# A change to a kernel

A Trainium2 kernel in raw Bass. Each change is traced through the code before it is run; then its result is given, and at the end why.

## The inputs

From the reference program:

~~~python
kernel_name = 'mk_gnn_resnorm_d1_gnn_r32_53ad30'
_drawn_inputs = setup_inputs
def setup_inputs(seed: int=0):
    np.random.seed(seed)
    _w = jnp.asarray
    def _rec_inputs():
        import jax
        import jax.numpy as jnp
        _gk = jax.random.key(seed)
        x = -0.0005121 + 1.001 * jax.random.normal(jax.random.fold_in(_gk, 1), (3125, 64), jnp.float32)
        _s = jax.random.randint(jax.random.fold_in(_gk, 2), (25000,), 0, 3125, jnp.int32)
        _d = jax.random.randint(jax.random.fold_in(_gk, 3), (25000,), 0, 3125, jnp.int32)
        _loop = jnp.arange(3125, dtype=jnp.int32)
        src = jnp.concatenate([_s, _d, _loop])
        dst = jnp.concatenate([_d, _s, _loop])
        _o = jnp.argsort(dst, stable=True)
        src = src[_o]
        dst = dst[_o]
        edge_weight1 = 0.000614103 + 0.999867 * jax.random.normal(jax.random.fold_in(_gk, 12), (53125, 1), jnp.float32)
        return (x, src, dst, edge_weight1)
    x, src, dst, edge_weight1 = _rec_inputs()
    def _L0_gnn_setup():
        import jax, jax.numpy as jnp
        import numpy as np
        N_NODES = 50000
        N_EDGES = 25000
        IN_C, HID_C, OUT_C = (64, 128, 64)
        def _mp_layer(x, src, dst, edge_attr, W, b):
            n = x.shape[0]
            loops = jnp.arange(n, dtype=src.dtype)
            src2 = jnp.concatenate([src, loops])
            dst2 = jnp.concatenate([dst, loops])
            ea2 = jnp.concatenate([edge_attr, jnp.zeros((n, edge_attr.shape[1]), dtype=edge_attr.dtype)], axis=0)
            x_i = x[dst2]
            x_j = x[src2]
            msg = jnp.concatenate([x_i, x_j, ea2], axis=1) @ W + b
            agg = jax.ops.segment_sum(msg, dst2, num_segments=n)
            return jax.nn.relu(agg)
        key = jax.random.key(seed)
        k = jax.random.split(key, 8)
        x = jax.random.normal(k[0], (N_NODES, IN_C), dtype=jnp.float32)
        edge_index = jax.random.randint(k[1], (2, N_EDGES), 0, N_NODES, dtype=jnp.int64)
        edge_attr = jax.random.normal(k[2], (N_EDGES, 1), dtype=jnp.float32)
        s1 = 1.0 / np.sqrt(2 * IN_C + 1)
        s2 = 1.0 / np.sqrt(2 * HID_C + 1)
        W1 = jax.random.uniform(k[3], (2 * IN_C + 1, HID_C), jnp.float32, -s1, s1)
        b1 = jax.random.uniform(k[4], (HID_C,), jnp.float32, -s1, s1)
        W2 = jax.random.uniform(k[5], (2 * HID_C + 1, OUT_C), jnp.float32, -s2, s2)
        b2 = jax.random.uniform(k[6], (OUT_C,), jnp.float32, -s2, s2)
        return {'x': x, 'edge_index': edge_index, 'edge_attr': edge_attr, 'W1': W1, 'b1': b1, 'W2': W2, 'b2': b2}
    _L0_gnn_all = _L0_gnn_setup()
    _L0_gnn_in = {k: v for k, v in _L0_gnn_all.items() if k in ('W1', 'b1', 'W2', 'b2')}
    del _L0_gnn_all
    return {'x': x, 'src': src, 'dst': dst, 'edge_weight1': edge_weight1, 'L0_gnn_W1': _L0_gnn_in['W1'], 'L0_gnn_b1': _L0_gnn_in['b1'], 'L0_gnn_W2': _L0_gnn_in['W2'], 'L0_gnn_b2': _L0_gnn_in['b2']}
def setup_inputs(seed=0):
    import zlib
    import numpy as np
    out = dict(_drawn_inputs(seed))
    spreads = {}
    factors = {}
    for name, (base, spread) in spreads.items():
        noise = np.random.default_rng([zlib.crc32(name.encode()), seed]).standard_normal(out[name].shape)
        drawn = base * np.exp(spread * noise) if base else spread * noise
        out[name] = jnp.asarray(drawn.astype(out[name].dtype))
    for name, factor in factors.items():
        out[name] = (out[name] * factor).astype(out[name].dtype)
    return out
~~~

## The kernel

This version passes the check below. Parts that the changes do not touch are left out, as marked.

~~~python
import concourse.bass as bass
from concourse import mybir
from contextlib import ExitStack
FP32 = mybir.dt.float32
BF16 = mybir.dt.bfloat16
I32 = mybir.dt.int32
FP16 = mybir.dt.float16
ALU = mybir.AluOpType
ACT = mybir.ActivationFunctionType
AX = mybir.AxisListType
N = 3125
C = 64
HID = 128
Q = 125
G = N // Q
EPS = 1e-5
SLOTS = 128
LOOPS = 5
WD = 5
K = N // WD
J = K // Q
PW = 3 * C
XC = C + 1
XW = 3 * XC
WINDOWS = G * G
SET = 8
NSETS = -(-WINDOWS // SET)
EP = 3
EPILOGUES = tuple((a, min(a + EP, G)) for a in range(0, G, EP))
LEAD = 4
KEY_BLOCK = {1: 7, 2: 19, 3: 38, 4: 48}
SUM_SET = {0: 16, 1: 24, 2: 31, 3: 45, 4: 54}
TURN = (21, 29, 35, 41, 50, 60, 69, 78, 82)
def set_size(k):
    return min(SET, WINDOWS - k * SET)
def last_set(g):
    return (g * G + G - 1) // SET
def turn_block(i):
    return TURN[i]
def last_set_block(g):
    return (g * G + G - 1) // SET
XA = 12
KB = 12
VROWS = EP * KB
VFROM = 128 - VROWS
VHALF = 64
ROUND = 12582912.0
LIFT = 64.0
CODE = 128.0
MID = N // 2
BATCHES = ((0, 6), (6, 12), (12, 16), (16, 19), (19, 22), (22, 25))
def gnn(nc, x, x_tiles, dst, edges, edge_attr, W1, b1, W2, b2, out, E):
    EC = E // Q
    BG = max(b - a for a, b in BATCHES)
    with ExitStack() as ctx:
        def sb(name, shape, dt):
            return ctx.enter_context(nc.sbuf_tensor(name, shape, dt))
        def pb(name, shape, dt):
            return ctx.enter_context(nc.psum_tensor(name, shape, dt))
        def sem(name):
            return ctx.enter_context(nc.semaphore(name))
        se_dram = nc.dram_tensor("se_scratch", [N], FP32, kind="Internal").ap()
        w1c = sb("w1c", [128, HID], FP32)
        bw = sb("bw", [128, EP, HID], BF16)
        b2w2 = sb("b2w2", [Q, 2, C], FP32)
        w2c = sb("w2c", [HID, 2 * C], FP32)
        ident = sb("ident", [128, 128], FP32)
        ident16 = sb("ident16", [128, Q], BF16)
        iota2 = sb("iota2", [128, SLOTS, 2], BF16)
        thr_neg = sb("thr_neg", [Q, J], FP32)
        x_nat = sb("x_nat", [Q, G, C], FP32)
        base = sb("base", [Q, G, C], FP32)
        se = sb("se", [Q, G], FP32)
        se_rest = sb("se_rest", [Q, G, 2], FP32)
        stats_flat = sb("stats", [Q, VFROM + G * KB], BF16)
        stats = stats_flat[:, VFROM:VFROM + G * KB].rearrange("p (g k) -> p g k", g=G)
        adj = sb("adj", [128, G * G * Q + 1], BF16)
        adj4 = adj[:, 0:G * G * Q].rearrange("p (g h e) -> p g h e", g=G, h=G)
        still = adj[:, 4 * G * Q:4 * G * Q + 512]
        assert 4 * G >= (LEAD + 3) * SET
        free = [G * G * Q]
        def tail(shape, dt):
            n = 1
            for s in shape[1:]:
                n *= s
            n *= 2 if dt in (FP32, I32) else 1
            free[0] -= n + n % 2
            ap = adj[0:shape[0], free[0] - free[0] % 2:free[0] - free[0] % 2 + n]
            free[0] -= free[0] % 2
            if dt is not BF16:
                ap = ap.bitcast(dt)
            if len(shape) == 3:
                ap = ap.rearrange("p (a b) -> p a b", a=shape[1])
            return ap
        se_w = tail([Q, J, WD], FP32)
        se_junk = tail([Q, J * WD, SLOTS], BF16)
        attrs = tail([Q, J, SLOTS], FP32)
        d_f = tail([Q, J, SLOTS], FP32)
        off_idx = tail([Q, J], I32)
        sums_group = free[0] // (G * Q)
# ... lines 101 to 121 left out
        cnt2 = tail([Q, J], FP32)
        assert free[0] // (G * Q) > 5 and sums_group > 5 * (J - 1) + 2
        keys = sb("keys", [128, WINDOWS, 2], BF16)
        keyl, keyr = keys[:, :, 0], keys[:, :, 1]
        oh = [sb(f"oh{s}", [128, SET, Q, 2], BF16) for s in range(3)]
        x3_flat = sb("x3", [Q, G * XW + 1], BF16)
        x3 = x3_flat[:, 0:G * XW].rearrange("p (g c) -> p g c", g=G)
# ... lines 129 to 131 left out
        turn = sb("turn", [128, EP * Q], FP32)
        turn_last = oh[1][:, :, :, :].rearrange("p a b c -> p (a b c)").bitcast(FP32)
        def flat(i):
            return turn_last if i == len(EPILOGUES) - 1 else turn[:, :]
        used = [0]
        def late(shape):
            n = 2
            for d in shape[1:]:
                n *= d
            ap = x3_flat[:, used[0]:used[0] + n].bitcast(FP32)
            used[0] += n
            if len(shape) == 3:
                ap = ap.rearrange("p (a b) -> p a b", a=shape[1])
            return ap
        f_o = late([Q, BG, C])
        f_p = late([Q, BG, C + 1])
# ... lines 148 to 166 left out
        def z_cols(n):
            return epb[0:Q, 0, 0:n * 2 * C].rearrange("p (m c) -> p m c", c=2 * C)
        def bank2(g):
            s = g % 6
            return pset[s // 2][:, s % 2, 0:PW] if s < 4 else acc[5 - s][:, 0:PW]
        MW = C + 2
        BANK_GROUPS = 512 // MW
        NBANK = -(-G // BANK_GROUPS)
        gz_dram = nc.dram_tensor("gz_scratch", [N, C], FP32, kind="Internal").ap()
# ... lines 176 to 183 left out
        g_idx = tail([Q, 1], I32)
        g_msg = tail([Q, MW], FP32)
        g_dst = tail([Q, 1], FP32)
        g_free = tail([1, 2], FP32)
        g_zero = tail([1, 512], FP32)
        g_sum = tail([Q, G, MW], FP32)
        g_v = tail([Q, 2], FP32)
        go = tail([Q, G, C], FP32)
        ge = tail([Q, G, C], FP32)
        gm = tail([Q, G], FP32)
        gs = tail([Q, G], FP32)
        gw = tail([Q, G], FP32)
        g_bw1 = tail([2, HID], FP32)
        g_bw2 = tail([2, C], FP32)
        g_vt = tail([2, Q], FP32)
        g_u = tail([Q, 2 * C], FP32)
        g_ut = tail([2 * C, Q], FP32)
        g_ht = tail([HID, Q], FP32)
        g_zs = tail([Q, 3 * C], FP32)
        g_t1 = tail([Q, C], FP32)
        g_acc = [pset[b // 2][:, b % 2, :] for b in range(NBANK)]
        assert free[0] >= 0
        deg_ready = sem("deg_ready")
        degs_ready = sem("degs_ready")
        flag_ready = sem("flag_ready")
        g_sems = {n: sem("g_" + n) for n in (
            "loaded", "consts", "idx_ready", "attr_ready0", "attr_ready1", "gathered0", "gathered1",
            "oh_ready0", "oh_ready1", "chunk_done0", "chunk_done1", "dst_ready", "acc_done", "sum_ready",
            "u_ready", "t_ready", "ut_ready", "h_ready", "ht_ready", "zp_ready", "zs_ready", "t1_ready",
            "base_ready", "z_stored", "fin", "fin_act", "out_stored")}
        dst_in = sem("dst_in")
        w_in = sem("w_in")
        b_in = sem("b_in")
        b2_in = sem("b2_in")
        xnat_in = [sem("xnat_in0"), sem("xnat_in1")]
        pairs_in = [sem(f"pairs_in{j}") for j in range(J)]
        attrs_in = [sem(f"attrs_in{j}") for j in range(J)]
        se_out = [sem(f"se_out{j}") for j in range(J)]
        se_in = [sem(f"se_in{j}") for j in range(J)]
        o_out = [sem("o_out0"), sem("o_out1")]
        consts = sem("consts")
        still_ready = sem("still_ready")
        pick_consts = sem("pick_consts")
        rowsf_ready = sem("rowsf_ready")
        pick_ready = sem("pick_ready")
        rows_done = sem("rows_done")
        rows_copied = sem("rows_copied")
        pickch = sem("pick_chain")
        off_ready = sem("off_ready")
        key_ready = sem("key_ready")
        dist_ready = sem("dist_ready")
        keyt_done = sem("keyt_done")
        keys_ready = sem("keys_ready")
        xs_rest = sem("xs_rest")
        xs_ready = sem("xs_ready")
        xm_ready = sem("xm_ready")
        xl_ready = sem("xl_ready")
        bp_ready = sem("bias_part_ready")
        br_ready = sem("bias_rest_ready")
        bw_in = sem("bw_in")
        sech = sem("se_chain")
        se_parts = sem("se_parts")
        se_ready = sem("se_ready")
        dch = sem("dve_chain")
        iota_ready = sem("iota_ready")
        oh_ready = sem("oh_ready")
        built = sem("built")
        evac = sem("evac")
        loops_ready = sem("loops_ready")
        zeros_ready = sem("zeros_ready")
        hi_ready = sem("hi_ready")
        rest_ready = sem("rest_ready")
        mid_ready = sem("mid_ready")
        acc_done = sem("acc_done")
        acc_read = sem("acc_read")
        u_ready = sem("u_ready")
        t_ready = sem("t_ready")
        ut_ready = sem("ut_ready")
        h_ready = sem("h_ready")
        ht_ready = sem("ht_ready")
        zp_ready = sem("zp_ready")
        z3_ready = sem("z3_ready")
        acc2_done = sem("acc2_done")
        acc2_read = sem("acc2_read")
        fch = sem("final_chain")
        fact = sem("final_act")
        at = {}
        block = ctx.enter_context(nc.Block())
        @block.gpsimd
        def _(gp):
            gp.iota(iota5, [[WD, Q]], base=0, channel_multiplier=0,
                    allow_small_or_imprecise_dtypes=True).then_inc(pick_consts, 1)
            gp.iota(block_of, [[Q * WD, J]], base=0, channel_multiplier=0,
                    allow_small_or_imprecise_dtypes=True).then_inc(pick_consts, 1)
            gp.iota(rows16[:, EC:EC + 1], [[0, 1]], base=0, channel_multiplier=1,
                    allow_small_or_imprecise_dtypes=True).then_inc(pick_consts, 1)
            gp.iota(thr_neg[:, :], [[-Q * WD, J]], base=0, channel_multiplier=-WD,
                    allow_small_or_imprecise_dtypes=True).then_inc(pick_consts, 1)
            gp.iota(thr_mid, [[Q * WD, J]], base=-MID, channel_multiplier=WD,
                    allow_small_or_imprecise_dtypes=True).then_inc(pick_consts, 1)
            gp.memset(ident[:, :], 0.0).then_inc(consts, 1)
            gp.wait_ge(consts, 1)
            gp.affine_select(out=ident[:, :], in_=ident[:, :], compare_op=ALU.not_equal, fill=1.0,
                             base=0, pattern=[[-1, 128]], channel_multiplier=1).then_inc(consts, 1)
            gp.wait_ge(consts, 2)
            gp.tensor_copy(ident16[:, :], ident[:, 0:Q]).then_inc(consts, 1)
            gp.memset(ones_f[:, :], 1.0)
            gp.iota(iota2[:, :, :], [[1, SLOTS], [0, 2]], base=int(CODE), channel_multiplier=0,
                    allow_small_or_imprecise_dtypes=True).then_inc(consts, 1)
            gp.memset(attrs[:, :, SLOTS - LOOPS:SLOTS], 0.0).then_inc(loops_ready, 1)
            gp.iota(pairs[:, :, 2 * (SLOTS - LOOPS):2 * SLOTS].rearrange("p j (e t) -> p j e t", t=2),
                    [[Q * WD, J], [1, WD], [0, 2]], base=0, channel_multiplier=WD).then_inc(loops_ready, 1)
            gp.memset(vt[:, :], 0.0).then_inc(zeros_ready, 1)
            gp.memset(bw[:, :, :], 0.0).then_inc(zeros_ready, 1)
            gp.memset(stats_flat[:, 0:VFROM], 0.0).then_inc(zeros_ready, 1)
            gp.memset(x3[:, :, C:XC], 1.0).then_inc(consts, 1)
            gp.memset(x3[:, :, XC + C:2 * XC], 0.0).then_inc(consts, 1)
            gp.memset(x3[:, :, 2 * XC + C:3 * XC], 0.0).then_inc(consts, 1)
            def gather_edges(j):
                gp.wait_ge(off_ready, j + 1)
                gp.indirect_dma_start(pairs[:, j, 0:2 * (SLOTS - LOOPS)], None, edges,
                                      bass.IndirectOffsetOnAxis(off_idx[:, j:j + 1], 0)).then_inc(pairs_in[j], 16)
            def gather_attrs(j):
                gp.indirect_dma_start(attrs[:, j, 0:SLOTS - LOOPS], None, edge_attr,
                                      bass.IndirectOffsetOnAxis(off_idx[:, j:j + 1], 0)).then_inc(attrs_in[j], 16)
            gather_edges(0)
            gather_attrs(0)
            gather_edges(1)
            gather_attrs(1)
            for j in range(2, J):
                gather_edges(j)
            for j in range(2, J):
                gather_attrs(j)
            def split_sums(j):
                s0, s1, s2 = (stats[:, 5 * j:5 * j + 5, 3 + 3 * k:6 + 3 * k] for k in range(3))
                v = se[:, 5 * j:5 * j + 5]
                r = se_rest[:, 5 * j:5 * j + 5, :]
                wide = [Q, 5, 3]
                gp.wait_ge(se_in[j], 16)
                gp.tensor_copy(s0, v.unsqueeze(2).broadcast_to(wide)).then_inc(sech, 1)
                gp.wait_ge(sech, 4 * j + 1)
                gp.tensor_tensor(r[:, :, 0], v, s0[:, :, 0], ALU.subtract).then_inc(sech, 1)
                gp.wait_ge(sech, 4 * j + 2)
                gp.tensor_copy(s1, r[:, :, 0:1].broadcast_to(wide)).then_inc(sech, 1)
                gp.wait_ge(sech, 4 * j + 3)
                gp.tensor_tensor(r[:, :, 1], r[:, :, 0], s1[:, :, 0], ALU.subtract).then_inc(sech, 1)
                gp.wait_ge(sech, 4 * j + 4)
                gp.tensor_copy(s2, r[:, :, 1:2].broadcast_to(wide)).then_inc(se_parts, 1)
            for j in range(J):
                split_sums(j)
            gp.wait_ge(flag_ready, 1)
            missed = gp.value_load(flag[0:1, 0:1], min_val=0, max_val=1)
            with gp.If(missed):
                gp.wait_ge(o_out[0], 16 * ((len(BATCHES) + 1) // 2))
                gp.wait_ge(o_out[1], 16 * (len(BATCHES) // 2))
                gp.memset(g_free[:, 0:1], 0.0).then_inc(g_sems["base_ready"], 1)
                gp.memset(g_free[:, 1:2], 0.0).then_inc(g_sems["z_stored"], 16)
                gp.memset(g_zero[:, :], 0.0).then_inc(g_sems["consts"], 1)
                gp.memset(g_msg[:, C + 1:C + 2], 1.0).then_inc(g_sems["consts"], 1)
                gp.iota(g_iota[:, :], [[1, N]], base=0, channel_multiplier=0,
                        allow_small_or_imprecise_dtypes=True).then_inc(g_sems["consts"], 1)
                gp.wait_ge(g_sems["loaded"], 16 * 6)
                for layer, table in ((0, x), (1, gz_dram)):
                    if layer:
                        gp.wait_ge(g_sems["z_stored"], 16 * (G + 1))
                    with gp.Fori(0, EC) as c:
                        gp.wait_ge(g_sems[f"chunk_done{layer}"], c + 1)
                        gp.tensor_copy(g_idx[:, :], g_edges[:, bass.ds(c, 1), 0]).then_inc(g_sems["idx_ready"], 1)
                        gp.wait_ge(g_sems["idx_ready"], c + 1 + layer * EC)
                        gp.tensor_copy(g_msg[:, C:C + 1], g_attr[:, bass.ds(c, 1)]).then_inc(g_sems[f"attr_ready{layer}"], 1)
                        gp.indirect_dma_start(g_msg[:, 0:C], None, table,
                                              bass.IndirectOffsetOnAxis(g_idx[:, 0:1], 0)).then_inc(g_sems[f"gathered{layer}"], 16)
                    if layer == 0:
                        with gp.Fori(0, G) as g:
                            gp.wait_ge(g_sems["t1_ready"], g + 1)
                            gp.tensor_tensor(base[:, bass.ds(g, 1), :], g_t1.unsqueeze(1), g_zs[:, 2 * C:3 * C].unsqueeze(1), ALU.add)\
                              .then_inc(g_sems["base_ready"], 1)
        @block.vector
        def _(dve):
            chain = [0]
            def link(ins):
                chain[0] += 1
                ins.then_inc(dch, 1)
                dve.wait_ge(dch, chain[0])
            dve.memset(still, 0.0).then_inc(still_ready, 1)
            dve.wait_ge(dst_in, 16)
            dve.wait_ge(pick_consts, 2)
            dve.tensor_tensor(edge_of, dst_rows[:, 0:2].unsqueeze(1).broadcast_to([Q, J, 2]),
                              block_of.unsqueeze(2).broadcast_to([Q, J, 2]), ALU.subtract).then_inc(pickch, 1)
            dve.wait_ge(pickch, 1)
            def pick_row(j):
                dve.tensor_scalar(past[:, j, :], iota5, edge_of[:, j, 1:2], None, ALU.is_gt).then_inc(pickch, 1)
                dve.wait_ge(pickch, j + 2)
                dve.scalar_tensor_tensor(out=pick[:, j, :], in0=iota5, scalar=edge_of[:, j, 0:1],
                                         in1=past[:, j, :], op0=ALU.is_gt, op1=ALU.subtract).then_inc(pick_ready, 1)
            def row_bank(j):
                return pset[j // 2][0:Q, j % 2, :] if j < 4 else epb[0:Q, 0, :]
            def offset(j):
                if j == 0:
                    dve.wait_ge(rows_done, 1)
                    row = row_bank(0)
                else:
                    dve.wait_ge(rows_copied, j)
                    row = row16[:, j, :]
                link(dve.tensor_scalar(junk[:, j, :], row[:, 0:EC], thr_mid[:, j:j + 1], None, ALU.is_lt, ALU.add,
                                       accum_out=cnt2[:, j:j + 1]))
                dve.scalar_tensor_tensor(out=off_idx[:, j:j + 1], in0=row[:, EC:EC + 1], scalar=float(EC),
                                         in1=cnt2[:, j:j + 1], op0=ALU.mult, op1=ALU.add).then_inc(off_ready, 1)
            pick_row(0)
            pick_row(1)
            dve.wait_ge(pick_consts, 5)
            offset(0)
            for j in range(2, J):
                pick_row(j)
            for j in range(1, J):
                offset(j)
            def key_distances(j):
                dve.wait_ge(pairs_in[j], 16)
                dve.wait_ge(loops_ready, 2)
                dve.tensor_scalar(d_f[:, j, :], pairs[:, j, 1::2], thr_neg[:, j:j + 1], None, ALU.add)
                link(dve.tensor_scalar(q_f[:, j, :], pairs[:, j, 0::2], -float(Q // 2), 1.0 / Q, ALU.add, ALU.mult))
            def key_tiles(j):
                link(dve.tensor_scalar(hi_f[:, j, :], q_f[:, j, :], ROUND, LIFT - ROUND, ALU.add, ALU.add))
            def key_sums(j):
                link(dve.scalar_tensor_tensor(out=m_f[:, j, :], in0=d_f[:, j, :], scalar=1.0 / WD, in1=hi_f[:, j, :],
                                              op0=ALU.mult, op1=ALU.add))
                dve.tensor_tensor(lo_f[:, j, :], q_f[:, j, :], hi_f[:, j, :], ALU.subtract)
                dve.scalar_tensor_tensor(out=key_f[:, j, :], in0=d_f[:, j, :], scalar=float(WD - 1), in1=m_f[:, j, :],
                                         op0=ALU.is_le, op1=ALU.mult).then_inc(key_ready, 1)
            def attr_sums(j, r0, r1):
                dve.wait_ge(attrs_in[j], 16)
                for r in range(r0, r1):
                    dve.scalar_tensor_tensor(out=se_junk[:, j * WD + r, :], in0=d_f[:, j, :], scalar=float(r),
                                             in1=attrs[:, j, :], op0=ALU.is_equal, op1=ALU.mult,
                                             accum_out=se_w[:, j, r:r + 1]).then_inc(se_ready, 1)
            def onehots(k):
                n = set_size(k)
                if k >= 3:
                    dve.wait_ge(built, k - 2)
                dve.tensor_tensor(
                    out=oh[k % 3][:, 0:n, :, :],
                    in0=iota_p.unsqueeze(1).broadcast_to([128, n, Q, 2]),
                    in1=keys[:, k * SET:k * SET + n, :].unsqueeze(2).broadcast_to([128, n, Q, 2]),
                    op=ALU.is_equal).then_inc(oh_ready, 1)
            def rest_of_x(i, a, b):
                dve.wait_ge(xs_ready, i + 1)
                dve.tensor_tensor(x_rest[:, a:b, :], x_nat[:, a:b, :], x3[:, a:b, 0:C], ALU.subtract).then_inc(xs_rest, 1)
            def low_of_x(i, a, b):
                dve.wait_ge(xm_ready, i + 1)
                dve.tensor_tensor(x3[:, a:b, 2 * XC:2 * XC + C], x_rest[:, a:b, :], x3[:, a:b, XC:XC + C], ALU.subtract)\
                   .then_inc(xl_ready, 1)
            def bias_rest(k):
                before = brows[VHALF:128, :] if k == 0 else brest[VHALF:128, k - 1, :]
                dve.wait_ge(bp_ready, k + 1)
                dve.tensor_tensor(brest[VHALF:128, k, :], before, bpart[VHALF:128, k, :], ALU.subtract).then_inc(br_ready, 1)
            def reduce_sums(g):
                i, m = divmod(g, EP)
                dve.wait_ge(acc_done, g + 1)
                if i >= 2 and m == 0:
                    dve.wait_ge(t_ready, i - 1)
                dve.tensor_reduce(u[i % 2][:, m, C:2 * C + 1], acc[g % 2][0:Q, 0:XW].rearrange("p (t c) -> p c t", t=3), AX.X, ALU.add)\
                   .then_inc(acc_read, 1)
            def z_rest(i):
                a, b = EPILOGUES[i]
                n = b - a
                dve.wait_ge(hi_ready, i + 1)
                dve.tensor_tensor(u[i % 2][:, 0:n, 0:C], z_cols(n)[:, :, 0:C], z3[:, a:b, 0:C], ALU.subtract)\
                   .then_inc(rest_ready, 1)
            def z_low(i):
                a, b = EPILOGUES[i]
                dve.wait_ge(mid_ready, i + 1)
                dve.tensor_tensor(z3[:, a:b, 2 * C:3 * C], u[i % 2][:, 0:b - a, 0:C], z3[:, a:b, C:2 * C], ALU.subtract)\
                   .then_inc(z3_ready, 1)
            key_distances(0)
            key_tiles(0)
            key_sums(0)
            rest_of_x(0, 0, XA)
            bias_rest(0)
            dve.wait_ge(consts, 7)
            dve.tensor_copy(iota_bank[:, 0:Q], iota2[:, 0:Q, :].rearrange("p q t -> p (q t)").bitcast(FP32)).then_inc(iota_ready, 1)
            dve.wait_ge(iota_ready, 1)
            dve.wait_ge(keys_ready, 1)
            onehots(0)
            onehots(1)
            onehots(2)
            onehots(3)
            low_of_x(0, 0, XA)
            onehots(4)
            rest_of_x(1, XA, G)
            for k in range(5, NSETS):
                for j in range(1, J):
                    if k * SET <= j * Q < (k + 1) * SET:
                        dve.wait_ge(keys_ready, j + 1)
                onehots(k)
                if k == 6:
                    low_of_x(1, XA, G)
                if k == 9:
                    bias_rest(1)
                for j in range(1, J):
                    if k == KEY_BLOCK[j] + 2:
                        dve.wait_ge(dist_ready, j)
                        key_tiles(j)
                    if k == KEY_BLOCK[j] + 3:
# ... lines 487 to 502 left out
            def fpost(ins):
                fc[0] += 1
                ins.then_inc(fch, 1)
            def flink(ins):
                fpost(ins)
                dve.wait_ge(fch, fc[0])
            def base_of(a, b):
                def over(t):
                    return t.unsqueeze(2).broadcast_to([Q, b - a, C])
                def along(k):
                    return b2w2[:, k:k + 1, :].broadcast_to([Q, b - a, C])
                late_part = f_t[:, 0:b - a, :]
                dve.tensor_tensor(base[:, a:b, :], base[:, a:b, :], along(0), ALU.add)
                flink(dve.tensor_tensor(late_part, over(se[:, a:b]), along(1), ALU.mult))
                flink(dve.tensor_tensor(base[:, a:b, :], base[:, a:b, :], over(stats[:, a:b, 0]), ALU.mult))
                flink(dve.tensor_tensor(base[:, a:b, :], base[:, a:b, :], late_part, ALU.add))
# ... lines 519 to 530 left out
            for i, (a, b) in enumerate(BATCHES):
# ... lines 532 to 559 left out
                at["variance", i] = fc[0]
                fpost(dve.tensor_scalar(ve, var, EPS, None, ALU.add))
                dve.wait_ge(fact, na + 2)
                flink(dve.tensor_tensor(c, mean, log, ALU.subtract))
# ... lines 564 to 577 left out
                if i == 1:
                    dve.wait_ge(degs_ready, 1)
                    dve.tensor_scalar(flag[:, :], epb[0:1, 0, 0:1], float(E + N), None, ALU.not_equal)\
                       .then_inc(flag_ready, 1)
            dve.wait_ge(flag_ready, 1)
            missed = dve.value_load(flag[0:1, 0:1], min_val=0, max_val=1)
            with dve.If(missed):
# ... lines 585 to 587 left out
                def link(ins):
                    chain[0] += 1
                    ins.then_inc(g_sems["fin"], 1)
                    dve.wait_ge(g_sems["fin"], chain[0])
                dve.wait_ge(g_sems["consts"], 3)
                dve.wait_ge(g_sems["loaded"], 16 * 6)
                for layer in range(2):
                    with dve.Fori(0, EC) as c:
                        dve.wait_ge(g_sems[f"chunk_done{layer}"], c + 1)
                        dve.tensor_copy(g_dst[:, :], g_edges[:, bass.ds(c, 1), 1]).then_inc(g_sems["dst_ready"], 1)
                        dve.wait_ge(g_sems["dst_ready"], c + 1 + layer * EC)
                        dve.tensor_scalar(g_onehot[:, :], g_iota[:, :], g_dst[:, 0:1], None, ALU.is_equal)\
                           .then_inc(g_sems[f"oh_ready{layer}"], 1)
                    dve.wait_ge(g_sems["acc_done"], layer + 1)
# ... lines 602 to 607 left out
                    if layer == 0:
                        with dve.Fori(0, G) as g:
                            dve.wait_ge(g_sems["base_ready"], g + 1)
                            dve.tensor_scalar(g_v[:, 0:1], g_sum[:, bass.ds(g, 1), C + 1], 1.0, None, ALU.add)\
                               .then_inc(g_sems["u_ready"], 1)
                            dve.tensor_copy(g_v[:, 1:2], g_sum[:, bass.ds(g, 1), C])
                            dve.tensor_tensor(g_u[:, C:2 * C].unsqueeze(1), g_sum[:, bass.ds(g, 1), 0:C],
                                              x_nat[:, bass.ds(g, 1), :], ALU.add)
                            dve.wait_ge(g_sems["u_ready"], 2 * g + 1)
                            dve.tensor_scalar(g_u[:, 0:C].unsqueeze(1), x_nat[:, bass.ds(g, 1), :], g_v[:, 0:1], None, ALU.mult)\
                               .then_inc(g_sems["u_ready"], 1)
                            dve.wait_ge(g_sems["zs_ready"], g + 1)
# ... lines 620 to 623 left out
                link(dve.tensor_tensor(go[:, :, :], g_sum[:, :, 0:C], base[:, :, :], ALU.add))
                link(dve.tensor_scalar(go[:, :, :], go[:, :, :], 0.0, None, ALU.max))
                link(dve.tensor_reduce(gm[:, :], go[:, :, :], AX.X, ALU.max))
                link(dve.tensor_tensor(go[:, :, :], go[:, :, :], bc(gm), ALU.subtract))
# ... lines 628 to 632 left out
                link(dve.tensor_reduce(gm[:, :], go[:, :, :], AX.X, ALU.add))
                link(dve.tensor_scalar(gm[:, :], gm[:, :], 1.0 / C, None, ALU.mult))
                link(dve.tensor_tensor(go[:, :, :], go[:, :, :], bc(gm), ALU.subtract))
                dve.wait_ge(g_sems["fin_act"], 3)
# ... lines 637 to 641 left out
        def _(act):
# ... lines 643 to 645 left out
            def copy_row(j):
                act.wait_ge(rows_done, j + 1)
                row = pset[j // 2][0:Q, j % 2, :] if j < 4 else epb[0:Q, 0, :]
                act.activation(row16[:, j, :], row[:, 0:EC + 1], ACT.Copy).then_inc(rows_copied, 1)
            for j in range(1, J):
                copy_row(j)
            def cast_bias(k):
                if k == 0:
                    act.wait_ge(b_in, 16 * 2 * EP)
                else:
                    act.wait_ge(br_ready, k)
                act.activation(bpart[VHALF:128, k, :], brows[VHALF:128, :] if k == 0 else brest[VHALF:128, k - 1, :], ACT.Copy).then_inc(bp_ready, 1)
            def cast_x(i, a, b):
                act.wait_ge(xnat_in[i], 16)
                act.activation(x3[:, a:b, 0:C], x_nat[:, a:b, :], ACT.Copy).then_inc(xs_ready, 1)
            def cast_middle_x(i, a, b):
                act.wait_ge(xs_rest, i + 1)
                act.activation(x3[:, a:b, XC:XC + C], x_rest[:, a:b, :], ACT.Copy).then_inc(xm_ready, 1)
            cast_bias(0)
            cast_x(0, 0, XA)
            def copy_keys(bank, j):
                act.wait_ge(keyt_done, j + 1)
                act.activation(keyl[:, j * Q:(j + 1) * Q], bank[:, 0:Q], ACT.Copy, scale=float(Q),
                               bias=float(Q // 2) + Q * LIFT + CODE)
                act.activation(keyr[:, j * Q:(j + 1) * Q], bank[:, Q:2 * Q], ACT.Copy, scale=float(WD),
                               bias=CODE - WD * LIFT).then_inc(keys_ready, 1)
            copy_keys(acc[0][:, 0:2 * Q], 0)
            cast_middle_x(0, 0, XA)
            def distances(j):
                act.wait_ge(pairs_in[j], 16)
                act.wait_ge(loops_ready, 2)
                act.wait_ge(pick_consts, 4)
                act.activation(d_f[:, j, :], pairs[:, j, 1::2], ACT.Identity, bias=thr_neg[:, j:j + 1])
                act.activation(q_f[:, j, :], pairs[:, j, 0::2], ACT.Copy, scale=1.0 / Q, bias=-float(Q // 2) / Q)\
                   .then_inc(dist_ready, 1)
            def evacuate(k):
                w, end = k * SET, k * SET + set_size(k)
                if w <= sums_group * G < end:
                    for j in range(J):
                        act.wait_ge(se_out[j], 16)
                if w <= 6 * G < end:
                    act.wait_ge(bw_in, 16 * 3 * EP)
                act.wait_ge(built, k + 1)
                rows = pset[k % 2][0:Q, :, :].rearrange("p b (w c) -> p (b w) c", c=128)
                while w < end:
                    g, i = divmod(w, G)
                    n = min(end - w, G - i)
                    ins = act.activation(adj4[0:Q, g, :, i * WD:(i + n) * WD].rearrange("p h (w e) -> p h w e", e=WD),
                                         rows[:, w - k * SET:w - k * SET + n, 0:WD * G].rearrange("p w (h e) -> p h w e", h=G),
                                         ACT.Copy)
                    w += n
                ins.then_inc(evac, 1)
            def scale_x(i):
                a, b = EPILOGUES[i]
                for s in xnat_in:
                    act.wait_ge(s, 16)
                act.wait_ge(acc_read, b)
                if i >= 2:
                    act.wait_ge(z3_ready, i - 1)
                act.activation(stats[:, a:b, 0:3], u[i % 2][:, 0:b - a, 2 * C:2 * C + 1].broadcast_to([Q, b - a, 3]), ACT.Copy)
                for m in range(b - a):
                    ins = act.activation(u[i % 2][:, m, 0:C], x_nat[:, a + m, :], ACT.Copy, scale=u[i % 2][:, m, 2 * C:2 * C + 1])
                ins.then_inc(u_ready, 1)
            def copy_turned(i):
                n = (EPILOGUES[i][1] - EPILOGUES[i][0]) * Q
                act.wait_ge(t_ready, i + 1)
                if i == 0:
                    act.wait_ge(zeros_ready, 2)
                act.activation(flat(i)[:, 0:n], epb[:, 0, 0:n], ACT.Copy)
                act.activation(vt[VHALF:128, :], epb[VHALF:128, 0, EP * Q:(EP + 1) * Q], ACT.Copy).then_inc(ut_ready, 1)
            def copy_hidden(i):
                n = (EPILOGUES[i][1] - EPILOGUES[i][0]) * Q
                act.wait_ge(h_ready, i + 1)
                act.activation(flat(i)[:, 0:n], epb[:, 0, 0:n], ACT.Relu).then_inc(ht_ready, 1)
            def cast_high(i):
                a, b = EPILOGUES[i]
                act.wait_ge(zp_ready, i + 1)
                act.activation(base[:, a:b, :], z_cols(b - a)[:, :, C:2 * C], ACT.Copy)
                act.activation(z3[:, a:b, 0:C], z_cols(b - a)[:, :, 0:C], ACT.Copy).then_inc(hi_ready, 1)
            def cast_middle(i):
                a, b = EPILOGUES[i]
                act.wait_ge(rest_ready, i + 1)
                act.activation(z3[:, a:b, C:2 * C], u[i % 2][:, 0:b - a, 0:C], ACT.Copy).then_inc(mid_ready, 1)
# ... lines 729 to 731 left out
            for k in range(2, LEAD):
                evacuate(k)
            for b in range(NSETS):
                if b + LEAD < NSETS:
                    evacuate(b + LEAD)
                if b == 0:
# ... lines 738 to 763 left out
            copy_turned(last)
            cast_middle(last - 1)
            copy_hidden(last)
            cast_high(last)
            cast_middle(last)
            na = 0
            for i, (a, b) in enumerate(BATCHES):
                n = b - a
                act.wait_ge(fch, at["shifted", i])
                act.activation(f_e[:, 0:n, :], f_o[:, 0:n, :], ACT.Exp).then_inc(fact, 1)
                act.wait_ge(fch, at["sums", i])
                act.activation(f_l[:, 0:n], f_s[:, 0:n], ACT.Ln).then_inc(fact, 1)
                act.wait_ge(fch, at["variance", i])
                act.activation(f_g[:, 0:n], f_mv[:, 0:n, 1], ACT.Ln, bias=EPS).then_inc(fact, 1)
                act.wait_ge(fact, na + 3)
                act.activation(f_y[:, 0:n], f_g[:, 0:n], ACT.Exp, scale=-0.5).then_inc(fact, 1)
                na += 4
            act.wait_ge(flag_ready, 1)
            missed = act.value_load(flag[0:1, 0:1], min_val=0, max_val=1)
            with act.If(missed):
                act.wait_ge(o_out[0], 16 * ((len(BATCHES) + 1) // 2))
                act.wait_ge(o_out[1], 16 * (len(BATCHES) // 2))
                with act.Fori(0, G) as g:
                    act.wait_ge(g_sems["t_ready"], g + 1)
                    act.activation(g_ut, epb[:, 0, 0:Q], ACT.Copy)
                    act.activation(g_vt, epb[0:2, 0, Q:2 * Q], ACT.Copy).then_inc(g_sems["ut_ready"], 1)
                    act.wait_ge(g_sems["h_ready"], g + 1)
                    act.activation(g_ht, epb[:, 0, 256:256 + Q], ACT.Relu).then_inc(g_sems["ht_ready"], 1)
                    act.wait_ge(g_sems["zp_ready"], g + 1)
                    act.wait_ge(g_sems["base_ready"], g + 1)
                    act.wait_ge(g_sems["z_stored"], 16 * (g + 1))
                    act.activation(g_zs, epb[0:Q, 0, 0:3 * C], ACT.Copy).then_inc(g_sems["zs_ready"], 1)
                act.wait_ge(g_sems["fin"], 4)
                act.activation(ge[:, :, :], go[:, :, :], ACT.Exp).then_inc(g_sems["fin_act"], 1)
                act.wait_ge(g_sems["fin"], 5)
                act.activation(gw[:, :], gs[:, :], ACT.Ln).then_inc(g_sems["fin_act"], 1)
                act.wait_ge(g_sems["fin"], 10)
                act.activation(ge[:, :, :], go[:, :, :], ACT.Square).then_inc(g_sems["fin_act"], 1)
                act.wait_ge(g_sems["fin"], 11)
                act.activation(gw[:, :], gs[:, :], ACT.Sqrt, scale=1.0 / C, bias=EPS).then_inc(g_sems["fin_act"], 1)
        @block.tensor
        def _(pe):
            def keep_going(n):
                for _ in range(n):
                    pe.matmul(acc[1][:, :], still[:, 0:128], still, start=True, stop=True)
            pe.wait_ge(still_ready, 1)
            keep_going(10)
            pe.wait_ge(rowsf_ready, 1)
            pe.wait_ge(pick_consts, 3)
            for j in range(J):
                pe.wait_ge(pick_ready, j + 1)
                row = pset[j // 2][0:Q, j % 2, :] if j < 4 else epb[0:Q, 0, :]
                pe.matmul(row[:, 0:EC + 1], pick[:, j, :], rows16, start=True, stop=True).then_inc(rows_done, 1)
            pe.wait_ge(consts, 2)
            def turn_keys(bank, j):
                pe.wait_ge(key_ready, j + 1)
                pe.transpose(bank[:, 0:Q], lo_f[:, j, :], ident[0:Q, 0:Q])
                pe.transpose(bank[:, Q:2 * Q], key_f[:, j, :], ident[0:Q, 0:Q]).then_inc(keyt_done, 1)
            keep_going(11)
            turn_keys(acc[0], 0)
            keep_going(8)
            def build(k):
                if k >= 2:
                    pe.wait_ge(evac, k - 1)
                pe.wait_ge(oh_ready, k + 1)
                for i in range(set_size(k)):
                    ins = pe.matmul(pset[k % 2][0:Q, i // 4, i % 4 * 128:i % 4 * 128 + WD * G],
                                    oh[k % 3][:, i, :, 0], oh[k % 3][:, i, :, 1], start=True, stop=True)
                ins.then_inc(built, 1)
            def layer1(g, h0, h1):
                if h0 == 0:
                    pe.wait_ge(evac, last_set(g) + 1)
                    if g == 0:
                        pe.wait_ge(xm_ready, 1)
                        pe.wait_ge(xl_ready, 1)
                        pe.wait_ge(keys_ready, 1)
                    if g >= 2:
                        pe.wait_ge(acc_read, g - 1)
                for h in range(h0, h1):
                    if g == 0 and h == XA:
                        pe.wait_ge(xm_ready, 2)
                        pe.wait_ge(xl_ready, 2)
                    ins = pe.matmul(acc[g % 2][0:Q, 0:XW], adj4[0:Q, g, h, :], x3[:, h, :],
                                    start=(h == 0), stop=(h == G - 1))
                if h1 == G:
                    ins.then_inc(acc_done, 1)
            def turn_sums(i):
                a, b = EPILOGUES[i]
                pe.wait_ge(u_ready, i + 1)
                pe.wait_ge(se_parts, (b - 1) // 5 + 1)
                pe.wait_ge(rest_ready, i)
                if i == 0:
                    pe.wait_ge(zeros_ready, 3)
                keys_before = [j for j in range(1, J) if KEY_BLOCK[j] <= turn_block(i)]
                if keys_before:
                    pe.wait_ge(keys_ready, keys_before[-1] + 1)
                for m in range(b - a):
                    pe.transpose(epb[:, 0, m * Q:(m + 1) * Q], u[i % 2][:, m, 0:2 * C], ident[0:Q, 0:Q])
                pe.matmul(epb[:, 0, EP * Q:(EP + 1) * Q], stats_flat[:, VFROM + b * KB - 128:VFROM + b * KB], ident16[0:Q, :], start=True, stop=True)\
                  .then_inc(t_ready, 1)
            def hidden(i):
                groups = EPILOGUES[i][1] - EPILOGUES[i][0]
                n = groups * Q
                if i == 0:
                    pe.wait_ge(w_in, 16 * 3)
                    pe.wait_ge(bw_in, 16 * 3 * EP)
                pe.wait_ge(ut_ready, i + 1)
                pe.matmul(epb[:, 0, 0:n], w1c[:, :], flat(i)[:, 0:n], start=True, stop=False)
                for m in range(groups):
                    ins = pe.matmul(epb[:, 0, m * Q:(m + 1) * Q], bw[:, EP - groups + m, :], vt[:, :],
                                    start=False, stop=(m == groups - 1))
                ins.then_inc(h_ready, 1)
            def messages(i):
                a, b = EPILOGUES[i]
                pe.wait_ge(ht_ready, i + 1)
                for m in range(b - a):
                    ins = pe.matmul(z_cols(b - a)[:, m, :], flat(i)[:, m * Q:(m + 1) * Q], w2c[:, :], start=True, stop=True)
                ins.then_inc(zp_ready, 1)
            def layer2(g, h0, h1):
                for h in range(h0, h1):
                    ins = pe.matmul(bank2(g)[0:Q, :], adj4[0:Q, g, h, :], z3[:, h, :],
                                    start=(h == 0), stop=(h == G - 1))
                if h1 == G:
                    ins.then_inc(acc2_done, 1)
            for k in range(LEAD):
                build(k)
                if k < LEAD - 1:
                    keep_going(1)
            for b in range(NSETS):
                if b < NSETS - LEAD and b != 2:
                    build(b + LEAD)
                i, end = b * SET, b * SET + set_size(b)
                while i < end:
                    g, h = divmod(i, G)
# ... lines 898 to 1033 left out
def kernel(x, src, dst, edge_weight1, L0_gnn_W1, L0_gnn_b1, L0_gnn_W2, L0_gnn_b2):
# ... lines 1035 to 1039 left out
    E = src.shape[0]
# ... lines 1041 to 1043 left out
    first = _np.asarray(dst)[::E // Q][1:]
    dst_rows = _np.concatenate([_np.concatenate([[-1], first])[:, None], _np.concatenate([first, [N]])[:, None],
                                _np.asarray(dst).reshape(Q, -1)], axis=1).astype(_np.int32)
    attr = _np.concatenate([_np.asarray(edge_weight1)[:, 0], _np.zeros(128, _np.float32)])[:, None]
    x_tiles = _np.asarray(x).reshape(G, Q, C).transpose(1, 0, 2)
    for name, a in (("x", x), ("x_tiles", x_tiles), ("dst", dst_rows), ("edges", edges), ("edge_attr", attr), ("W1", L0_gnn_W1), ("b1", L0_gnn_b1),
# ... lines 1050 to 1052 left out
        args.append(nc.dram_tensor(f"in_{name}", a.shape, _mybir.dt.from_np(a.dtype), kind="ExternalInput").ap())
    out = nc.dram_tensor("out_0", [N, C], _mybir.dt.float32, kind="ExternalOutput").ap()
    gnn(nc, *args, out, E)
    r = _run(nc, [arrays], core_ids=[0])
    return r.results[0]["out_0"]
~~~

## The check

Each version is built for the chip and then run in the instruction-level simulator with its race detector on. The run must end, and the outputs must be finite and agree with the reference within bounds. A version can fail by a data race, a semaphore race, a deadlock, NaN or inf, wrong values, a read of memory that it has not written, or a refusal by the build. The simulator fills memory that was never written with NaN and refuses most reads of bytes that still belong to an earlier tile.

## Change 1, to the kernel above

~~~diff
--- before.py
+++ after.py
@@ -31,6 +31,11 @@
 KEY_BLOCK = {1: 7, 2: 19, 3: 38, 4: 48}
 SUM_SET = {0: 16, 1: 24, 2: 31, 3: 45, 4: 54}
 TURN = (21, 29, 35, 41, 50, 60, 69, 78, 82)
+SHARED_FROM = 12
+OWN = SET - 1
+SPLIT_BLOCK = {0: 24, 1: 32, 2: 39, 3: 53, 4: 62}
+def shared(k):
+    return SHARED_FROM <= k < NSETS - 1
 def set_size(k):
     return min(SET, WINDOWS - k * SET)
 def last_set(g):
@@ -247,6 +252,7 @@
         dch = sem("dve_chain")
         iota_ready = sem("iota_ready")
         oh_ready = sem("oh_ready")
+        last_ready = sem("last_onehot_ready")
         built = sem("built")
         evac = sem("evac")
         loops_ready = sem("loops_ready")
@@ -329,8 +335,21 @@
                 gp.tensor_tensor(r[:, :, 1], r[:, :, 0], s1[:, :, 0], ALU.subtract).then_inc(sech, 1)
                 gp.wait_ge(sech, 4 * j + 4)
                 gp.tensor_copy(s2, r[:, :, 1:2].broadcast_to(wide)).then_inc(se_parts, 1)
-            for j in range(J):
-                split_sums(j)
+            def last_onehot(k):
+                gp.wait_ge(built, k - 2)
+                for j in range(J):
+                    if k * SET <= j * Q < (k + 1) * SET or k == SHARED_FROM and j * Q < k * SET <= (j + 1) * Q:
+                        gp.wait_ge(keys_ready, j + 1)
+                for side in range(2):
+                    ins = gp.tensor_scalar(oh[k % 3][:, OWN, :, side], iota2[:, 0:Q, side],
+                                           keys[:, k * SET + OWN, side:side + 1], None, ALU.is_equal)
+                ins.then_inc(last_ready, 1)
+            for k in range(NSETS):
+                for j in range(J):
+                    if k == SPLIT_BLOCK[j]:
+                        split_sums(j)
+                if shared(k):
+                    last_onehot(k)
             gp.wait_ge(flag_ready, 1)
             missed = gp.value_load(flag[0:1, 0:1], min_val=0, max_val=1)
             with gp.If(missed):
@@ -417,7 +436,7 @@
                                              in1=attrs[:, j, :], op0=ALU.is_equal, op1=ALU.mult,
                                              accum_out=se_w[:, j, r:r + 1]).then_inc(se_ready, 1)
             def onehots(k):
-                n = set_size(k)
+                n = OWN if shared(k) else set_size(k)
                 if k >= 3:
                     dve.wait_ge(built, k - 2)
                 dve.tensor_tensor(
@@ -827,6 +846,8 @@
                     pe.wait_ge(evac, k - 1)
                 pe.wait_ge(oh_ready, k + 1)
                 for i in range(set_size(k)):
+                    if shared(k) and i == OWN:
+                        pe.wait_ge(last_ready, k - SHARED_FROM + 1)
                     ins = pe.matmul(pset[k % 2][0:Q, i // 4, i % 4 * 128:i % 4 * 128 + WD * G],
                                     oh[k % 3][:, i, :, 0], oh[k % 3][:, i, :, 1], start=True, stop=True)
                 ins.then_inc(built, 1)
~~~

### Trace

1. The diff, hunk by hunk.
 - Constants: `SHARED_FROM = 12`, `OWN = 7`, `SPLIT_BLOCK`, and `shared(k)`. WINDOWS is 625 and NSETS is 79, so shared sets are k = 12..77.
 - A new semaphore `last_ready`.
 - GpSimd: `last_onehot(k)` writes `oh[k % 3][:, 7, :, side]` and reads `iota2` and `keys`. `split_sums(j)` moves into a loop over sets, at k = 24, 32, 39, 53, 62.
 - Vector: `onehots(k)` fills 7 windows in shared sets instead of 8.
 - TensorE: `build(k)` waits on `last_ready` before window 7 of a shared set.

2. Coverage of the windows. Set 11 is not shared, and Vector writes windows 88..95. Set 12 covers 96..103: Vector writes slots 0..6, and GpSimd writes slot 7 from `keys[:, 103, :]`. Set 77 covers 616..623, with window 623 in slot 7. Set 78 has `set_size` 1, is not shared, and Vector writes slot 0. Every slot that a matmul reads has one writer. Is `OWN` ever beyond a set's size? Only set 78 is short, and `k < NSETS - 1` excludes it.

3. Shapes and legality. Output `oh[...][:, 7, :, side]` is [128, 125] with step 2, `iota2[:, 0:Q, side]` is [128, 125] with step 2, and the scalar `keys[:, w, side:side+1]` is [128, 1]. All are in SBUF, so GpSimd touches no PSUM. The Vector form reads `iota_p`, fed from `iota_bank`; the new one reads `iota2` directly, which avoids that bank. The scalar is bf16. The Trainium skill, on scalar operands of the Vector engine, lets a [P, 1] operand be read at its own dtype. It does not say this for GpSimd, so some risk remains with the builder.

4. Values. `iota2` holds 128..252 in columns 0..124, as integers below 256 that bf16 holds exactly. Both sides of each pair hold the same number through `[0, 2]`. Vector compares the same numbers with the same keys, since `iota_bank` is a bit-exact copy of these pairs. `is_equal` writes 1 or 0 in bf16. The results agree.

5. Is `iota2` complete before GpSimd reads it? GpSimd's iota carries the fourth `consts` increment. Vector runs `dve.wait_ge(consts, 7)` before `onehots(0)`, TensorE waits for `oh_ready`, and `last_onehot(12)` starts with `gp.wait_ge(built, 10)`. That chain orders the read after the write, whatever the cores do. No printed line writes `iota2` again. Lines that are left out could alias it, and they are not guessed at.

6. Are the keys there? Block j holds windows 125j..125j+124. For k = 12 the second clause gives j = 0 (0 < 96 <= 125), so there is a wait for `keys_ready` 1. The starts 125, 250, 375 and 500 lie in sets 15 (120..127), 31 (248..255), 46 (368..375) and 62 (496..503). The waits are for 2, 3, 4 and 5 in those sets. In set 46 window 375 is slot 7 itself, and `46*8 <= 375 < 376` catches it. Between these sets the earlier wait still holds. Both key copies are on ScalarE, and the second carries the increment; that queue is strict FIFO, and the same increment guards Vector's reads of both sides.

7. Reuse of a buffer. `oh[k % 3]` was last read by set k-3. `built` reaches k-2 once set k-3 is done, and both writers wait for that: k = 12 waits for 10, k = 40 for 38, k = 77 for 75. Vector's old write to slot 7 in sets 9..11 precedes `oh_ready`, hence `built`, hence GpSimd's write. In one set Vector has slots 0..6 and GpSimd slot 7, so no byte is shared.

8. Does one increment cover both sides? Only side 1 carries `ins.then_inc(last_ready, 1)`. Each Q7 core does its own 16 partitions in order, and the skill's GPSIMD page has an instruction complete only when all eight cores are done and writes have landed. So side 0 has landed too. The two sides name different bf16 elements. Neither GpSimd instruction reads the other's output.

9. Counts. GpSimd gives one increment per shared set, in order. TensorE waits for k-11: 1 at k = 12, 29 at k = 40, 66 at k = 77, of 66 in total. No other engine increments it. `build(k)` still increments `built` at its last matmul, so slot 7's read is covered.

10. Could the interleaved `split_sums` close a cycle? At k = 24 GpSimd waits for `se_in[0]` before `last_onehot(24)`. Sets to 23 can be built, `built` reaches 24, and Vector may run to `onehots(26)`. `SUM_SET[0]` is 16, ten sets earlier. For j = 1..4 Vector reaches 34, 41, 55 and 64 against 24, 31, 45 and 54. The exact spread of `attr_sums` and the DMA issue lines are left out, but the room is ten sets each time.

11. The TensorE side: `turn_sums(i)` waits for `se_parts >= (b-1)//5 + 1`. At block 21 it needs 1, at 29 needs 2, at 35 needs 2, at 41 needs 3, at 50 needs 3, at 60 needs 4, at 69 needs 5. Block 29 builds set 33 first, which needs GpSimd past `split_sums(1)` at 32. Block 41 builds set 45, past 39; block 60 builds 64, past 53 and 62. Each part therefore comes from a GpSimd step that block needs anyway. The `sech` numbers 4j+1..4j+4 keep their order of j.

12. Could a key wait on GpSimd block the keys? At k = 15 GpSimd waits for `keys_ready` 2. `KEY_BLOCK[1]` is 7, where TensorE builds set 11, and Vector makes `key_tiles(1)` after set 9. Sets 12..14 have already been supplied. At 31, 46 and 62 the key blocks are 19, 38 and 48, whose builds are 23, 42 and 52; the distance is 8, 4 and 10 sets. For j = 3, Vector's `key_tiles` falls at set 40 and sums at 41 or so, and sets to 45 can be built without GpSimd's step 46. Unprinted placement of `turn_keys` has three blocks of room there. The wait closes.

13. The tail. `turn_last` reuses `oh[1]`, whose last set is 76. The last epilogue writes 125 fp32 columns, 500 bytes, which is slot 0 alone, while slot 7 starts at byte 3500. ScalarE has by then waited for `built` through `evacuate(76)`. The fallback branch still follows all GpSimd sets, and no semaphore it uses has changed.

14. Weighing. The riskiest new access is GpSimd's write of slot 7 beside Vector's slots; `gp.wait_ge(built, k - 2)` closes the reuse side, and `pe.wait_ge(last_ready, k - SHARED_FROM + 1)` the read. The bf16 scalar on GpSimd and the hidden placement of sums and keys leave a residue. No printed line gives a fault, so the expectation is that the version will pass.

Verdict before the run: it passes the check (chance of passing: 82 in 100).

### Result

The version passed the check. It also gave the right result on a Trainium2 chip.

## Why change 1 passed

A near version deadlocked:

~~~text
DeadlockException: Deadlock detected!
simulate(): machine quiescent with 29 timeline(s) still parked — deadlock:
  core 0 I-1473: parked on SemWait { wait: SyncWait { sync_type: semaphore, id: 195, ant_name: Some("t_ready"), wait_mode: sem_ge_imm, wait_value: Some(2), wait_reg: None }, receive_overhead_ns: 8 }
  core 0 I-198: parked on SemWait { wait: SyncWait { sync_type: semaphore, id: 185, ant_name: Some("built"), wait_mode: sem_ge_imm, wait_value: Some(35), wait_reg: None }, receive_overhead_ns: 35 }
[cut]
~~~

From that version to this one:

~~~diff
--- before.py
+++ after.py
@@ -34,5 +34,5 @@
 SHARED_FROM = 12
 OWN = SET - 1
-SPLIT_BLOCK = {0: 29, 1: 38, 2: 45, 3: 58, 4: 67}
+SPLIT_BLOCK = {0: 24, 1: 32, 2: 39, 3: 53, 4: 62}
 def shared(k):
     return SHARED_FROM <= k < NSETS - 1
~~~

The riskiest spot is the move of `split_sums` into GpSimd's loop over sets, because TensorE needs its result in `turn_sums` while GpSimd needs `built` from TensorE. `turn_sums(1)` belongs to block 29 and covers groups 3..5, so `pe.wait_ge(se_parts, (b - 1) // 5 + 1)` asks for 2. That block starts with `build(33)`, after which `built` is 34.

Here `SPLIT_BLOCK` puts `split_sums(1)` at 32. GpSimd reaches it after `last_onehot(31)`, whose `gp.wait_ge(built, k - 2)` asks for 29. The slot-7 one-hot of set 33 comes later still, so `build(33)` already implies that the second split has been passed.

The near version has `1: 38`. GpSimd must first finish `last_onehot(37)`, which waits for `built` 35. TensorE is held in block 29 with `built` at 34, waiting for `se_parts` 2. The message prints a wait for `built` 35, likely this one, and a wait for `t_ready` 2, likely `copy_turned(1)`. It does not print the `se_parts` wait. The rule comes from the code: queues run in order, so a part must precede every GpSimd wait that its consumer's block cannot yet meet.

Slot reuse is held by the same `built` wait, and the read by `pe.wait_ge(last_ready, k - SHARED_FROM + 1)`.

The trace in hindsight. The forecast was right. Step 11 decided it: it counted the `se_parts` demands and paired block 29 with `build(33)` and the split at 32, which is the cycle the near version closes. The result settles step 3's doubt that the builder might refuse a bf16 `[128, 1]` scalar on GpSimd, and the chip's right result supports it there. Steps 5, 10, 12 and 13 leaned on left-out lines: possible aliases of `iota2`, the calls of `attr_sums` and the DMA issue, the calls of `turn_keys`, and the tail. The pass shows no failure from them, but the lines themselves stay unseen.

To carry over. When one engine's in-order queue takes on work that waits for another engine's progress, check for each result it still owes that engine that every earlier wait in the queue is met by what the consumer has finished before it blocks, with the real counts.
